# A change to a kernel

A Trainium2 kernel in Tile. Each change is traced through the code before it is run; then its result is given, and at the end why.

## The inputs

From the reference program:

~~~python
kernel_name = 'mk_prb_d1_jaxref_r8_3e673c'
~~~

The reference program's inputs, by name, type and shape:

~~~text
L0_attn_x: float32 [8, 512, 128]
L0_attn_ln_g: float32 [128]
L0_attn_ln_b: float32 [128]
L0_attn_combine_w: float32 [128, 256]
L0_attn_combine_b: float32 [128]
L0_attn_f_in_w: float32 [512, 128]
L0_attn_f_conv_w: float32 [256, 4]
L0_attn_f_conv_b: float32 [256]
L0_attn_f_x_w: float32 [40, 256]
L0_attn_f_dt_w: float32 [256, 8]
L0_attn_f_dt_b: float32 [256]
L0_attn_f_A_log: float32 [256, 16]
L0_attn_f_D: float32 [256]
L0_attn_f_out_w: float32 [128, 256]
L0_attn_b_in_w: float32 [512, 128]
L0_attn_b_conv_w: float32 [256, 4]
L0_attn_b_conv_b: float32 [256]
L0_attn_b_x_w: float32 [40, 256]
L0_attn_b_dt_w: float32 [256, 8]
L0_attn_b_dt_b: float32 [256]
L0_attn_b_A_log: float32 [256, 16]
L0_attn_b_D: float32 [256]
L0_attn_b_out_w: float32 [128, 256]
L0_ffn_router_w: float32 [8, 128]
L0_ffn_gate_w: float32 [8, 352, 128]
L0_ffn_up_w: float32 [8, 352, 128]
L0_ffn_down_w: float32 [8, 128, 352]
~~~

## The kernel

This version passes the check below.

~~~python
from collections import defaultdict
from contextlib import ExitStack
from types import SimpleNamespace
import concourse.bass as bass
import concourse.tile as tile
from concourse import mybir
from concourse._compat import with_exitstack
from concourse.masks import make_identity
F32 = mybir.dt.float32
BF16 = mybir.dt.bfloat16
I32 = mybir.dt.int32
AF = mybir.ActivationFunctionType
ALU = mybir.AluOpType
AX = mybir.AxisListType
P = 128
EPS = 1e-5
DIRS = ("f", "b")
L, D, DI, R, NS, KC, E = 512, 128, 256, 8, 16, 4, 8
NH, NJ = DI // P, L // P
ROWS, ROW_C, ROW_DT = 3 * NS, 64, 96
NX = ROW_DT + R
def columns():
    at, n = {}, 0
    fields = [("ln_g", 1), ("ln_b", 1), ("rout", E)]
    for d in DIRS:
        fields += [
            ((d, k), w) for k, w in (
                ("in", 2 * DI), ("conv_w", NH * KC), ("conv_b", NH), ("A_log", NH * NS),
                ("D", NH), ("x", NH * NX),
            )
        ]
    for d in DIRS:
        fields.append(((d, "out"), DI))
    fields += [("comb", 2 * D), ("dt", 2 * DI), ("comb_b", D)]
    for k, w in fields:
        at[k] = slice(n, n + w)
        n += w
    return at, n
@with_exitstack
def block_kernel(ctx: ExitStack, tc: tile.TileContext, a: dict, out: bass.AP):
    nc = tc.nc
    x = a["x"]
    NB = x.shape[0]
    NT = NB * NJ
    NC = a["expert_w"].shape[2] // (3 * P)
    NK = NT + E - 1
    PS = bass.MemoryType.PSUM
    def pool(name, bufs, **k):
        return ctx.enter_context(tc.tile_pool(name=name, bufs=bufs, **k))
    const, big, tmp = pool("const", 1), pool("big", 1), pool("tmp", 1)
    two, stp, rep, ffn = pool("two", 2), pool("stp", 4), pool("rep", 6), pool("ffn", 4)
    ps_y, ps_b = pool("ps_y", 1, space=PS), pool("ps_b", 4, space=PS)
    ps_mm = pool("ps_mm", 2, space=PS)
    dram = pool("dram", 1, space=bass.MemoryType.DRAM)
    def mm(shape, name):
        return ps_mm.tile(shape, F32, tag="mm", name=name)
    def term(shape, name):
        return ps_b.tile(shape, F32, tag="b", name=name)
    xt = big.tile([P, NT, D], F32, name="xt")
    at, width = columns()
    pk = const.tile([P, width], F32, name="pk")
    cuts = [0, at["f", "conv_w"].start, at["b", "in"].start, at["f", "out"].start, width]
    for b in range(NB):
        nc.sync.dma_start(
            xt[:, b * NJ : (b + 1) * NJ, :], x[b].rearrange("(j p) h -> p j h", p=P)
        )
    for lo, hi in zip(cuts, cuts[1:]):
        nc.scalar.dma_start(pk[:, lo:hi], a["pack"][:, lo:hi])
    def halves(k, n):
        return pk[:, at[k]].rearrange("p (h n) -> p h n", n=n)
    rout = pk[:, at["rout"]]
    comb = halves("comb", D)
    comb_b = pk[0:1, at["comb_b"]]
    w = {}
    for i, d in enumerate(DIRS):
        w[d, "in"] = pk[:, at[d, "in"]]
        w[d, "out"] = pk[:, at[d, "out"]]
        w[d, "dt"] = halves("dt", DI)[ROW_DT : NX + 1, i, :]
        for k, n in (("conv_w", KC), ("conv_b", 1), ("A_log", NS), ("D", 1), ("x", NX)):
            w[d, k] = halves((d, k), n)
    eps = const.tile([P, 1], F32, name="eps")
    nc.gpsimd.memset(eps, EPS)
    ident = const.tile([P, P], F32, name="ident")
    make_identity(nc, ident)
    exch = const.tile([P, P], F32, name="exch")
    nc.gpsimd.memset(exch, 0.0)
    nc.gpsimd.affine_select(
        out=exch, in_=exch, compare_op=ALU.not_equal, fill=1.0,
        base=-(P - 1), pattern=[[1, P]], channel_multiplier=1,
    )
    cdt = const.tile([P, L], F32, name="cdt")
    nc.gpsimd.memset(cdt[ROW_DT:], 1.0)
    before = const.tile([P, P], F32, name="before")
    nc.gpsimd.memset(before, 1.0)
    nc.gpsimd.affine_select(
        out=before, in_=before, compare_op=ALU.is_gt, fill=0.0,
        base=0, pattern=[[1, P]], channel_multiplier=-1,
    )
    ones = const.tile([P, P], F32, name="ones")
    nc.gpsimd.memset(ones, 1.0)
    ramp = const.tile([P, NK + 1], F32, name="ramp")
    nc.gpsimd.iota(
        ramp, pattern=[[1, NK + 1]], base=0, channel_multiplier=0,
        allow_small_or_imprecise_dtypes=True,
    )
    desc = const.tile([P, E], F32, name="desc")
    nc.gpsimd.iota(
        desc, pattern=[[-1, E]], base=E, channel_multiplier=0,
        allow_small_or_imprecise_dtypes=True,
    )
    sel = const.tile([ROWS, NS, P], BF16, name="sel")
    zero = const.tile([P, D], F32, name="zero")
    nc.gpsimd.memset(zero, 0.0)
    def weights(d, di):
        A = const.tile([P, NH, NS], F32, name=f"{d}_A")
        nc.scalar.activation(A, w[d, "A_log"], AF.Exp)
        nc.vector.tensor_scalar_mul(A, A, -1.0)
        w[d, "A"] = A
        dd = const.tile([P, NH, P], F32, name=f"{d}_dd")
        for h in range(NH):
            nc.gpsimd.tensor_scalar_mul(dd[:, h, :], ident, w[d, "D"][:, h, :])
        w[d, "dd"] = dd
    def selector():
        nc.gpsimd.memset(sel, 0.0)
        for k in range(3):
            nc.gpsimd.affine_select(
                out=sel, in_=sel, compare_op=ALU.not_equal, fill=1.0,
                base=-k * NS, pattern=[[-1, NS], [0, P]], channel_multiplier=1,
            )
    def project_weights(d, di):
        mo = const.tile([P, NH, D], F32, name=f"{d}_mo")
        p = mm([P, NH, D], f"pm_{d}")
        for h in range(NH):
            nc.tensor.matmul(
                p[:, h, :], w[d, "out"][:, h * P : (h + 1) * P], comb[:, di, :],
                start=True, stop=True,
            )
        nc.scalar.copy(mo, p)
        w[d, "mo"] = mo
    mv = const.tile([P, NT, 2], F32, name="mv")
    rs = const.tile([P, NT], F32, name="rs")
    rs2 = const.tile([P, NT], F32, name="rs2")
    var = const.tile([P, NT], F32, name="var")
    nw = const.tile([P, NT], F32, name="nw")
    xn = {}
    more = const.tile([P, NT], F32, name="more")
    less = const.tile([P, NT], F32, name="less")
    both = const.tile([P, NT], F32, name="both")
    off = const.tile([P, NT], F32, name="off")
    def stats(t):
        st = two.tile([P, 6], F32, tag="st", name=f"st_{t}", bufs=4)
        nc.vector.bn_stats(st, xt[:, t, :])
        nc.vector.bn_aggr(mv[:, t, :], st)
    def inverse_root(dst, src, bias):
        nc.scalar.activation(dst, src, AF.Ln, bias=bias)
        nc.scalar.activation(dst, dst, AF.Exp, scale=-0.5)
    def newton(dst, src, tmp_):
        nc.vector.tensor_mul(tmp_, dst, dst)
        nc.vector.tensor_mul(tmp_, tmp_, src)
        nc.vector.tensor_scalar(tmp_, tmp_, -0.5, 1.5, ALU.mult, ALU.add)
        nc.vector.tensor_mul(dst, dst, tmp_)
    def roots(lo, hi):
        k = slice(lo, hi)
        nc.vector.tensor_scalar_add(var[:, k], mv[:, k, 1], EPS)
        yield
        inverse_root(rs[:, k], mv[:, k, 1], eps)
        yield
        newton(rs[:, k], var[:, k], nw[:, k])
        nc.vector.tensor_mul(var[:, k], rs[:, k], rs[:, k])
        nc.vector.tensor_mul(var[:, k], var[:, k], mv[:, k, 1])
        nc.vector.tensor_scalar_add(var[:, k], var[:, k], EPS)
        yield
        inverse_root(rs2[:, k], var[:, k], 0.0)
        yield
        newton(rs2[:, k], var[:, k], nw[:, k])
        nc.vector.tensor_mul(both[:, k], rs[:, k], rs2[:, k])
        nc.vector.scalar_tensor_tensor(
            off[:, k], mv[:, k, 0], -1.0, both[:, k], ALU.mult, ALU.mult
        )
        nc.vector.scalar_tensor_tensor(
            less[:, k], mv[:, k, 0], -1.0, rs[:, k], ALU.mult, ALU.mult
        )
        nc.vector.tensor_scalar_add(more[:, k], rs[:, k], 1.0)
    def first_norm(t):
        if t % 8 == 0:
            xn[t // 8] = ffn.tile([P, 8, D], F32, tag="we", name=f"xn_{t}", bufs=5)
        nc.scalar.activation(
            xn[t // 8][:, t % 8, :], xt[:, t, :], AF.Identity,
            bias=less[:, t : t + 1], scale=rs[:, t : t + 1],
        )
    GROUP = 4
    M = {}
    def logits(b):
        if b == 0:
            room = ffn.tile([P, GROUP * NC * P], F32, tag="g", name="room", bufs=1)
            for i, k in enumerate(("pl", "hot", "num", "rank")):
                M[k] = room[:, i * NT * E : (i + 1) * NT * E]
            M["past"] = room[:, 4 * NT * E :]
            for k in ("pl", "hot", "rank"):
                M[k] = M[k].rearrange("p (t e) -> p t e", e=E)
        p = M["pt", b] = mm([P, L], f"pt_{b}")
        for j in range(NJ):
            nc.tensor.transpose(
                p[:, j * P : (j + 1) * P], xn[b // 2][:, b % 2 * NJ + j, :], ident
            )
    def turned(b):
        M["xnT", b] = two.tile([P, L], F32, name=f"xnT_{b}", tag="xnT", bufs=1)
        nc.scalar.copy(M["xnT", b], M["pt", b])
    def logits_mm(b):
        p = M["pl", b] = mm([P, NJ, E], f"pl_{b}")
        for j in range(NJ):
            nc.tensor.matmul(
                p[:, j, :], M["xnT", b][:, j * P : (j + 1) * P], rout, start=True, stop=True
            )
    def logits_end(b):
        nc.scalar.copy(M["pl"][:, b * NJ : (b + 1) * NJ, :], M["pl", b])
    def arrange():
        pl = M["pl"]
        mx = const.tile([P, NT], F32, name="mx")
        nc.vector.tensor_reduce(mx, pl, AX.X, ALU.max)
        hot = M["hot"]
        nc.vector.tensor_tensor(
            hot, pl, mx.unsqueeze(2).to_broadcast([P, NT, E]), ALU.is_equal
        )
        yield
        nc.vector.tensor_mul(hot, hot, desc.unsqueeze(1).to_broadcast([P, NT, E]))
        nc.vector.tensor_reduce(mx, hot, AX.X, ALU.max)
        nc.vector.tensor_tensor(
            hot, hot, mx.unsqueeze(2).to_broadcast([P, NT, E]), ALU.is_equal
        )
        yield
        flat = hot.rearrange("p t e -> p (t e)")
        pr = mm([P, NT, E], "pr_rank")
        nc.tensor.matmul(
            pr.rearrange("p t e -> p (t e)"), before, flat, start=True, stop=True
        )
        pn = mm([P, NT, E], "pn_rank")
        nc.tensor.matmul(
            pn.rearrange("p t e -> p (t e)"), ones, flat, start=True, stop=True
        )
        yield
        num, rank = M["num"].rearrange("p (e t) -> p e t", e=E), M["rank"]
        nc.scalar.copy(num, pn.rearrange("p t e -> p e t"))
        nc.scalar.copy(rank, pr)
        yield
        run = M["pl"].rearrange("p t e -> p (t e)").rearrange("p (e t) -> p e t", e=E)
        for e in range(E):
            nc.vector.tensor_tensor_scan(
                run[:, e, :], ones[:, :NT], num[:, e, :], 0.0, ALU.mult, ALU.add
            )
            if e == E // 2:
                yield
        yield
        steps = const.tile([P, NT], F32, name="steps")
        nc.vector.tensor_scalar_mul(steps, ramp[:, :NT], float(P))
        over = M["past"][:, : E * NT].rearrange("p (e t) -> p e t", e=E)
        nc.vector.tensor_tensor(
            over, run[:, :, NT - 1 : NT].to_broadcast([P, E, NT]),
            steps.unsqueeze(1).to_broadcast([P, E, NT]), ALU.is_gt,
        )
        tiles = const.tile([P, E], F32, name="tiles")
        nc.vector.tensor_reduce(tiles, over, AX.X, ALU.add)
        ends = const.tile([P, E], F32, name="ends")
        nc.vector.tensor_tensor_scan(ends, ones[:, :E], tiles, 0.0, ALU.mult, ALU.add)
        yield
        past = M["past"][:, : (NK + 1) * E].rearrange("p (k e) -> p k e", e=E)
        nc.vector.tensor_tensor(
            past, ramp.unsqueeze(2).to_broadcast([P, NK + 1, E]),
            ends.unsqueeze(1).to_broadcast([P, NK + 1, E]), ALU.is_ge,
        )
        whose = const.tile([P, NK + 1], F32, name="whose")
        nc.vector.tensor_reduce(whose, past, AX.X, ALU.add)
        M["whose"] = const.tile([P, NK + 1], I32, name="whose_i")
        nc.vector.tensor_scalar_min(M["whose"], whose, float(E - 1))
        yield
        nc.vector.tensor_sub(run, run, num)
        nc.vector.tensor_sub(tiles, ends, tiles)
        nc.vector.tensor_scalar_mul(tiles, tiles, float(P))
        nc.vector.tensor_add(run, run, tiles.unsqueeze(2).to_broadcast([P, E, NT]))
        yield
        nc.vector.tensor_add(rank, rank, run.rearrange("p e t -> p t e"))
        nc.vector.tensor_mul(rank, rank, hot)
        nc.vector.tensor_reduce(mx, rank, AX.X, ALU.add)
        M["row"] = const.tile([P, NT], I32, name="row_i")
        nc.vector.tensor_copy(M["row"], mx)
    sorted_in = dram.tile([NK * P, D], F32, name="sorted_in")
    sorted_out = dram.tile([NK * P, D], F32, name="sorted_out")
    def clear():
        nc.sync.dma_start(
            sorted_in.rearrange("(k p) h -> p k h", p=P),
            zero.unsqueeze(1).to_broadcast([P, NK, D]),
        )
    def scatter(t):
        i = nc.gpsimd.indirect_dma_start(
            sorted_in[:, :], bass.IndirectOffsetOnAxis(ap=M["row"][:, t : t + 1], axis=0),
            xn[t // 8][:, t % 8, :], None,
        )
        tc.add_to_no_dep_group("scatter", i.ins)
    def gather(t):
        nc.gpsimd.indirect_dma_start(
            xt[:, t, :], None,
            sorted_out[:, :], bass.IndirectOffsetOnAxis(ap=M["row"][:, t : t + 1], axis=0),
            compute_op=ALU.add,
        )
    T, G = {}, {}
    def expert_load(k):
        e = nc.sync.value_load(M["whose"][0:1, k : k + 1], min_val=0, max_val=E - 1)
        T[k] = ffn.tile([P, 3, NC, P], F32, tag="we", name=f"we_{k}", bufs=5)
        nc.sync.dma_start(
            T[k].rearrange("p g c i -> p (g c i)"),
            a["expert_w"][bass.ds(e, 1), :, :].rearrange("o p k -> p (o k)"),
        )
    def rows_of(ks, t):
        return t[ks[0] * P : (ks[-1] + 1) * P, :].rearrange("(k p) h -> p k h", p=P)
    def tokens_load(ks):
        G[ks[0], "x"] = ffn.tile([P, GROUP, D], F32, tag="xe", name=f"xe_{ks[0]}", bufs=1)
        nc.sync.dma_start(G[ks[0], "x"][:, : len(ks), :], rows_of(ks, sorted_in))
    def expert_in(ks):
        p = G[ks[0], "p"] = mm([P, GROUP, P], f"pxe_{ks[0]}")
        for i in range(len(ks)):
            nc.tensor.transpose(p[:, i, :], G[ks[0], "x"][:, i, :], ident)
    def expert_in_end(ks):
        t = ffn.tile([P, GROUP, P], F32, tag="xeT", name=f"xeT_{ks[0]}", bufs=1)
        nc.scalar.copy(t[:, : len(ks)], G[ks[0], "p"][:, : len(ks)])
        G[ks[0], "xT"] = t
    def expert_mm(ks, i, which):
        p = G[ks[i], which] = mm([P, NC, P], f"pg_{ks[i]}{which}")
        for c in range(NC):
            nc.tensor.matmul(
                p[:, c, :], T[ks[i]][:, which, c, :], G[ks[0], "xT"][:, i, :],
                start=True, stop=True,
            )
    def expert_gate_end(ks, i):
        if i == 0:
            G[ks[0], "g"] = ffn.tile(
                [P, GROUP, NC, P], F32, tag="g", name=f"g_{ks[0]}", bufs=1
            )
        nc.scalar.copy(G[ks[0], "g"][:, i], G[ks[i], 0])
    def expert_silu(ks):
        g = G[ks[0], "g"][:, : len(ks)]
        nc.scalar.activation(g, g, AF.Silu)
    def expert_up_end(ks, i):
        g = G[ks[0], "g"][:, i]
        nc.vector.tensor_mul(g, g, G[ks[i], 1])
    def expert_down(ks):
        p = G[ks[0], "p"] = mm([P, GROUP, D], f"pde_{ks[0]}")
        for i, k in enumerate(ks):
            for c in range(NC):
                nc.tensor.matmul(
                    p[:, i, :], G[ks[0], "g"][:, i, c, :], T[k][:, 2, c, :],
                    start=(c == 0), stop=(c == NC - 1),
                )
    def expert_down_end(ks):
        ye = ffn.tile([P, GROUP, D], F32, tag="ye", name=f"ye_{ks[0]}", bufs=1)
        nc.scalar.copy(ye[:, : len(ks)], G[ks[0], "p"][:, : len(ks)])
        nc.sync.dma_start(rows_of(ks, sorted_out), ye[:, : len(ks)])
    units = [(b, d) for b in range(NB) for d in DIRS]
    S = {}
    C = [{} for _ in units]
    def prepare(v):
        b, d = units[v]
        eng = nc.gpsimd if v else nc.vector
        bank = mm if v else term
        c = C[v]
        cw, cb = w[d, "conv_w"], w[d, "conv_b"]
        def norm():
            S[b] = tmp.tile([P, NJ, D], F32, tag="xm", name=f"xm_{b}")
            for j in range(NJ):
                t = b * NJ + j
                nc.scalar.activation(
                    S[b][:, j, :], xt[:, t, :], AF.Identity,
                    bias=off[:, t : t + 1], scale=both[:, t : t + 1],
                )
        def residual():
            for t in range(b * NJ, (b + 1) * NJ):
                nc.gpsimd.tensor_scalar(
                    xt[:, t, :], xt[:, t, :], more[:, t : t + 1], less[:, t : t + 1],
                    ALU.mult, ALU.add,
                )
        def turn():
            p = c["p"] = bank([P, L], f"ptm_{v}")
            for j in range(NJ):
                dst = p[:, j * P : (j + 1) * P]
                if d == "f":
                    nc.tensor.transpose(dst, S[b][:, j, :], ident)
                else:
                    nc.tensor.matmul(dst, S[b][:, NJ - 1 - j, :], exch, start=True, stop=True)
        def turn_end():
            c["xin"] = tmp.tile([P, L], F32, name=f"xin_{v}", tag="xin")
            nc.scalar.activation(
                c["xin"], c["p"], AF.Identity, bias=pk[:, at["ln_b"]], scale=pk[:, at["ln_g"]]
            )
        def inner(h):
            p = c["pi", h] = bank([P, L], f"pi_{v}{h}")
            nc.tensor.matmul(
                p, w[d, "in"][:, h * P : (h + 1) * P], c["xin"], start=True, stop=True
            )
        def inner_end(h):
            if h == 0:
                c["acc"] = tmp.tile([P, NH, L], F32, tag="q", name=f"acc_{v}")
            nc.scalar.activation(
                c["acc"][:, h, :], c["pi", h], AF.Identity,
                bias=cb[:, h, :], scale=cw[:, h, KC - 1 : KC],
            )
        def conv(h):
            p, acc = c["pi", h], c["acc"]
            for k in range(1, KC):
                nc.vector.scalar_tensor_tensor(
                    acc[:, h, k:], p[:, : L - k], cw[:, h, KC - 1 - k : KC - k],
                    acc[:, h, k:], ALU.mult, ALU.add,
                )
        def gates(k):
            p = c["pz", k] = bank([P, 2, DI], f"pz_{v}{k}")
            for j in range(2):
                t = (k * 2 + j) * P
                nc.tensor.matmul(
                    p[:, j, :], c["xin"][:, t : t + P], w[d, "in"][:, DI:],
                    start=True, stop=True,
                )
        def silu():
            c["z"] = two.tile([P, NJ, DI], F32, tag="z", name=f"z_{v}")
            c["u"] = two.tile([P, NH, L], F32, tag="u", name=f"u_{v}")
            for h in range(NH):
                nc.scalar.activation(c["u"][:, h, :], c["acc"][:, h, :], AF.Silu)
            for k in range(2):
                nc.scalar.activation(c["z"][:, 2 * k : 2 * k + 2, :], c["pz", k], AF.Silu)
        def after_silu():
            nc.scalar.preload_act_table_set("natural_log_exp_and_others")
        def proj():
            p = c["px"] = bank([P, L], f"px_{v}")
            for h in range(NH):
                nc.tensor.matmul(
                    p[:NX], w[d, "x"][:, h, :], c["u"][:, h, :],
                    start=(h == 0), stop=(h == NH - 1),
                )
        def tokens_b():
            p = c["pbt"] = bank([P, NJ, NS], f"pbt_{v}")
            for j in range(NJ):
                nc.tensor.transpose(
                    p[:, j, :], cdt[:NS, j * P : (j + 1) * P], ident[:NS, :NS]
                )
        def proj_end():
            nc.scalar.copy(cdt[:NX], c["px"][:NX])
            c["cd"] = dram.tile([NS, L], F32, tag="cd", name=f"cd_{v}", bufs=3)
            nc.sync.dma_start(c["cd"], cdt[ROW_C : ROW_C + NS])
            c["bc"] = two.tile([ROWS, L], BF16, tag="bc", name=f"bc_{v}")
            c["rest"] = tmp.tile([2 * NS, L], F32, tag="rest", name=f"rest_{v}")
            nc.scalar.copy(c["bc"], c["px"][:ROWS])
        def tokens_b_end():
            c["bt"] = two.tile([P, NJ, NS], F32, tag="bt", name=f"bt_{v}")
            nc.scalar.copy(c["bt"], c["pbt"])
        def split(k):
            m = (2 - k) * NS
            src = c["rest"] if k else cdt
            eng.tensor_sub(c["rest"][:m], src[:m], c["bc"][:m])
        def split_end(k):
            m = (2 - k) * NS
            nc.scalar.copy(c["bc"][:m], c["rest"][:m])
        def steps_of(h):
            p = c["pd", h] = bank([P, L], f"pd_{v}{h}")
            nc.tensor.matmul(
                p, w[d, "dt"][:, h * P : (h + 1) * P], cdt[ROW_DT : NX + 1],
                start=True, stop=True,
            )
        def size(h):
            if h == 0:
                c["q"] = tmp.tile([P, NH, L], F32, tag="q", name=f"q_{v}")
            nc.scalar.activation(c["q"][:, h, :], c["pd", h], AF.Abs)
        def powers():
            q = c["q"]
            nc.scalar.activation(q, q, AF.Exp, scale=-1.0)
            c["ln"] = tmp.tile([P, NH, L], F32, tag="yt", name=f"ln_{v}")
            nc.scalar.activation(c["ln"], q, AF.Ln, bias=1.0)
        def lost():
            c["w"] = tmp.tile([P, NH, L], F32, tag="w", name=f"w_{v}")
            nc.vector.tensor_scalar(c["w"], c["q"], 1.0, 1.0, ALU.add, ALU.subtract)
        def log1p():
            eng.tensor_sub(c["w"], c["q"], c["w"])
            eng.tensor_add(c["w"], c["w"], c["ln"])
        def delta(h):
            if h == 0:
                c["delta"] = two.tile([P, NH, L], F32, tag="delta", name=f"delta_{v}")
            nc.vector.scalar_tensor_tensor(
                c["delta"][:, h, :], c["pd", h], 0.0, c["w"][:, h, :], ALU.max, ALU.add
            )
        def times_u(h):
            if h == 0:
                c["du"] = two.tile([P, NH, L], F32, tag="du", name=f"du_{v}")
            eng.tensor_mul(c["du"][:, h, :], c["delta"][:, h, :], c["u"][:, h, :])
        def tokens_du(h):
            p = c["pdu", h] = bank([P, NJ, P], f"pdu_{v}{h}")
            for j in range(NJ):
                nc.tensor.transpose(
                    p[:, j, :], c["du"][:, h, j * P : (j + 1) * P], ident
                )
        def tokens_du_end(h):
            if h == 0:
                c["dut"] = two.tile([P, NJ, DI], F32, tag="dut", name=f"dut_{v}")
            nc.scalar.copy(c["dut"][:, :, h * P : (h + 1) * P], c["pdu", h])
        do = lambda f, *k: lambda: f(*k)
        if v == 0:
            return SimpleNamespace(**{
                k: f for k, f in locals().items() if callable(f)
            })
        first = [(-1, "ev2", norm), (0, "ev", residual)] if d == "f" else []
        return first + [
            (0, "pe", turn), (1, "ev", turn_end),
            (1, "pe", do(inner, 0)), (2, "ev", do(inner_end, 0)), (2, "dv", do(conv, 0)),
            (2, "pe", do(inner, 1)), (2, "pe", do(gates, 0)),
            (3, "ev", do(inner_end, 1)), (3, "dv", do(conv, 1)), (3, "pe", do(gates, 1)),
            (4, "ev", silu), (4, "ev2", after_silu),
            (4, "pe", proj), (5, "ev", proj_end),
            (5, "pe", do(steps_of, 0)), (5, "pe", tokens_b), (6, "ev", do(size, 0)),
            (6, "ev", tokens_b_end), (6, "pe", do(steps_of, 1)), (7, "ev", do(size, 1)),
            (6, "ev", do(split, 0)), (8, "ev2", do(split_end, 0)),
            (9, "ev2", do(split, 1)), (11, "ev2", do(split_end, 1)),
            (7, "ev", powers), (8, "dv", lost), (9, "ev", log1p),
            (10, "pe", do(steps_of, 0)), (11, "dv", do(delta, 0)),
            (11, "pe", do(steps_of, 1)), (12, "dv", do(delta, 1)),
            (12, "ev", do(times_u, 0)), (13, "ev", do(times_u, 1)),
            (12, "pe", do(tokens_du, 0)), (13, "ev", do(tokens_du_end, 0)),
            (13, "pe", do(tokens_du, 1)), (14, "ev", do(tokens_du_end, 1)),
        ]
    K = defaultdict(dict)
    NSTEP = len(units) * NS
    def part(s):
        u, n = divmod(s, NS)
        return units[u], n, C[u], K[s]
    def decay(s):
        if s >= NSTEP:
            return
        (b, d), n, c, k = part(s)
        k["dA"] = stp.tile([P, NH, L], F32, tag="dA", name=f"dA_{s}")
        for h in range(NH):
            nc.scalar.activation(
                k["dA"][:, h, :], c["delta"][:, h, :], AF.Exp,
                scale=w[d, "A"][:, h, n : n + 1],
            )
        k["cs"] = rep.tile([P, L], F32, tag="cs", name=f"cs_{s}")
        nc.sync.dma_start(k["cs"], c["cd"][n : n + 1, :].to_broadcast([P, L]))
    def scaled(s):
        if s >= NSTEP or s % 2 == 0:
            return
        _, n, c, k = part(s)
        k["dbt"] = two.tile([P, NJ, DI], F32, tag="dbt", name=f"dbt_{s}")
        for j in range(NJ):
            nc.scalar.activation(
                k["dbt"][:, j, :], c["dut"][:, j, :], AF.Copy,
                scale=c["bt"][:, j, n : n + 1],
            )
    def spread(s, h):
        if s >= NSTEP:
            return
        _, n, c, k = part(s)
        k["b", h] = ps_b.tile([P, L], F32, tag="b", name=f"b_{s}{h}")
        if n % 2:
            for j in range(NJ):
                nc.tensor.transpose(
                    k["b", h][:, j * P : (j + 1) * P],
                    k["dbt"][:, j, h * P : (h + 1) * P], ident,
                )
        elif h == 0:
            nc.tensor.matmul(k["b", 0], sel[:, n, :], c["bc"], start=True, stop=True)
    def product(s, h):
        if s >= NSTEP or s % 2:
            return
        _, n, c, k = part(s)
        nc.vector.tensor_mul(k["b", h], c["du"][:, h, :], k["b", 0])
    def scan(s, h):
        _, n, c, k = part(s)
        if h == 0:
            k["hs"] = stp.tile([P, NH, L], F32, tag="hs", name=f"hs_{s}", bufs=6)
        nc.vector.tensor_tensor_scan(
            k["hs"][:, h, :], k["dA"][:, h, :], k["b", h], 0.0, ALU.mult, ALU.add
        )
    def times_c(s):
        k = K[s]
        nc.gpsimd.tensor_mul(
            k["hs"], k["hs"], k["cs"].unsqueeze(1).to_broadcast([P, NH, L])
        )
    def sum_up(s):
        if not 0 <= s < NSTEP:
            return
        (b, d), n, c, k = part(s)
        if n == 0:
            c["py"] = ps_y.tile([P, NJ, DI], F32, tag="y", name=f"py_{s}")
            for j in range(NJ):
                for h in range(NH):
                    nc.tensor.matmul(
                        c["py"][:, j, h * P : (h + 1) * P],
                        c["u"][:, h, j * P : (j + 1) * P], w[d, "dd"][:, h, :],
                        start=(j % (NJ // 2) == 0 and h == 0), stop=False,
                        skip_group_check=True,
                    )
        for j in range(NJ):
            for h in range(NH):
                nc.tensor.matmul(
                    c["py"][:, j, h * P : (h + 1) * P],
                    k["hs"][:, h, j * P : (j + 1) * P], ident,
                    is_transpose=True, start=False, stop=(n == NS - 1),
                    skip_group_check=True,
                )
        del K[s]
    def conclude(v):
        b, d = units[v]
        c = C[v]
        def gate():
            c["yt"] = tmp.tile([P, NJ, DI], F32, tag="yt", name=f"yt_{v}")
            for k in range(0, NJ, 2):
                nc.vector.tensor_mul(
                    c["yt"][:, k : k + 2], c["py"][:, k : k + 2], c["z"][:, k : k + 2]
                )
        def back(h):
            p = c["pyb", h] = mm([P, L], f"pyb_{v}{h}")
            for j in range(NJ):
                dst = p[:, j * P : (j + 1) * P]
                if d == "f":
                    nc.tensor.transpose(dst, c["yt"][:, j, h * P : (h + 1) * P], ident)
                else:
                    nc.tensor.matmul(
                        dst, c["yt"][:, NJ - 1 - j, h * P : (h + 1) * P], exch,
                        start=True, stop=True,
                    )
        def back_end(h):
            if h == 0:
                c["y"] = tmp.tile([P, NH, L], F32, tag="y", name=f"y_{v}")
            nc.scalar.copy(c["y"][:, h, :], c["pyb", h])
        def project():
            p = c["po"] = mm([P, NJ, D], f"po_{v}")
            for j in range(NJ):
                for h in range(NH):
                    nc.tensor.matmul(
                        p[:, j, :], c["y"][:, h, j * P : (j + 1) * P], w[d, "mo"][:, h, :],
                        start=(h == 0), stop=(d == "b" and h == NH - 1),
                    )
                if d == "f":
                    nc.tensor.matmul(p[:, j, :], ones[0:1, :], comb_b, start=False, stop=True)
        def total():
            xs = xt[:, b * NJ : (b + 1) * NJ, :]
            nc.vector.tensor_add(xs, c["po"], xs)
        do = lambda f, *k: lambda: f(*k)
        return [
            (3, "dv0", gate),
            (3, "pe2", do(back, 0)), (4, "ev", do(back_end, 0)),
            (4, "pe2", do(back, 1)), (5, "ev", do(back_end, 1)),
            (8, "pe2", project), (9, "dv", total),
        ]
    def store(b):
        nc.sync.dma_start(
            out[b].rearrange("(j p) h -> p j h", p=P), xt[:, b * NJ : (b + 1) * NJ, :]
        )
    plan = defaultdict(list)
    def add(step, kind, f):
        plan[step, kind].append(f)
    def run(step, kind):
        for f in plan.pop((step, kind), ()):
            f()
    first = prepare(0)
    for v in range(1, len(units)):
        for n, kind, f in prepare(v):
            add((v - 1) * NS + n, kind, f)
    for v in range(len(units)):
        for n, kind, f in conclude(v):
            add((v + 1) * NS + n, kind, f)
    for t in range(NJ, NT):
        add(t // NJ - 1, "dv", lambda t=t: stats(t))
        add(9 + (t - NJ) // NJ, "ev2", lambda t=t: first_norm(t))
    rest_of = roots(NJ, NT)
    for step, kind in ((6, "dv"), (7, "ev2"), (7, "dv"), (8, "ev2"), (8, "dv")):
        add(step, kind, lambda: next(rest_of, None))
    for t in range(NJ):
        add(0, "ev2", lambda t=t: first_norm(t))
    add(1, "ev", first.residual)
    add(2, "ev2", lambda: weights("b", 1))
    add(8, "pe2", lambda: project_weights("f", 0))
    add(9, "pe2", lambda: project_weights("b", 1))
    for b in range(NB):
        m = (7, 10, 12, 13, 14, 15, NS + 6, NS + 7)[b]
        add(m, "pe2", lambda b=b: logits(b))
        add(m + 1, "ev2", lambda b=b: turned(b))
        add(m + 1, "pe2", lambda b=b: logits_mm(b))
        add(m + 2, "ev2", lambda b=b: logits_end(b))
    o = NS + 10
    order_of = arrange()
    for i, kind in (
        (0, "dv"), (0, "dv"), (1, "dv"), (2, "ev2"), (3, "dv"), (3, "dv"),
        (4, "dv"), (4, "dv"), (5, "dv"), (5, "dv"),
    ):
        add(o + i, kind, lambda: next(order_of, None))
    for i in range(NT):
        add(o + 7 + i * 24 // NT, "ev", lambda i=i: scatter(i))
    begin = 3
    groups = [list(range(k, min(k + GROUP, NK))) for k in range(0, NK, GROUP)]
    for g, ks in enumerate(groups):
        o = (begin + g) * NS
        for i, k in enumerate(ks):
            add(o + 9 + i // 2, "ev", lambda k=k: expert_load(k))
            m = o + (12, 13, 14, 14)[i]
            add(m, "pe2", lambda ks=ks, i=i: expert_mm(ks, i, 0))
            add(m + 1, "ev", lambda ks=ks, i=i: expert_gate_end(ks, i))
            m = o + NS + (6, 7, 7, 8)[i]
            add(m, "pe2", lambda ks=ks, i=i: expert_mm(ks, i, 1))
            add(m + 1, "dv", lambda ks=ks, i=i: expert_up_end(ks, i))
        add(o + 9, "ev", lambda ks=ks: tokens_load(ks))
        add(o + 11, "pe2", lambda ks=ks: expert_in(ks))
        add(o + 12, "ev", lambda ks=ks: expert_in_end(ks))
        add(o + NS + 4, "ev", lambda ks=ks: expert_silu(ks))
        add(o + NS + 9, "pe2", lambda ks=ks: expert_down(ks))
        add(o + NS + 10, "ev", lambda ks=ks: expert_down_end(ks))
    o = (begin + len(groups)) * NS + 11
    for i, b in enumerate((NB - 1, NB - 2, *range(NB - 2))):
        for j in range(NJ):
            add(o + i * NJ + j, "ev", lambda t=b * NJ + j: gather(t))
        add(max(o + (i + 1) * NJ, (2 * b + 2) * NS + 10), "ev", lambda b=b: store(b))
    clear()
    for t in range(NJ):
        stats(t)
    nc.scalar.preload_act_table_set("natural_log_exp_and_others")
    for _ in roots(0, NJ):
        pass
    weights("f", 0)
    selector()
    first.norm()
    first.turn()
    first.turn_end()
    for h in range(NH):
        first.inner(h)
        first.inner_end(h)
        first.conv(h)
    for h in range(NH):
        first.gates(h)
    first.silu()
    first.after_silu()
    first.proj()
    first.proj_end()
    first.tokens_b()
    first.split(0)
    for h in range(NH):
        first.steps_of(h)
        first.size(h)
    first.powers()
    first.lost()
    first.split_end(0)
    first.split(1)
    first.split_end(1)
    first.log1p()
    for h in range(NH):
        first.delta(h)
    AHEAD = 3
    decay(0)
    for h in range(NH):
        first.times_u(h)
    first.tokens_b_end()
    for h in range(NH):
        first.tokens_du(h)
    for h in range(NH):
        spread(0, h)
    product(0, 1)
    product(0, 0)
    decay(1)
    for h in range(NH):
        first.tokens_du_end(h)
    scaled(1)
    for h in range(NH):
        spread(1, h)
    decay(2)
    for s in range(NSTEP + 3):
        run(s, "ev")
        run(s, "ev2")
        decay(s + AHEAD)
        scaled(s + 3)
        run(s, "dv0")
        if s < NSTEP:
            scan(s, 0)
            spread(s + 2, 0)
            product(s + 1, 1)
            scan(s, 1)
            times_c(s)
            spread(s + 2, 1)
        sum_up(s - 3)
        run(s, "dv")
        product(s + 1, 0)
        run(s, "pe")
        run(s, "pe2")
    last = max(s for s, _ in plan)
    for s in range(NSTEP + 3, last + 1):
        for kind in ("ev", "ev2", "dv0", "dv", "pe", "pe2"):
            run(s, kind)
    assert not plan
def kernel(**inputs):
    import numpy as np
    import concourse.bacc as bacc
    from concourse.bass_utils import run_bass_kernel_spmd
    pre, ff = "L0_attn_", "L0_ffn_"
    src = {"x": inputs[pre + "x"]}
    dtype = src["x"].dtype
    at, width = columns()
    pack = np.zeros((P, width), dtype)
    def put(key, v):
        pack[:, at[key]] = np.asarray(v).reshape(P, -1)
    def by_half(v):
        v = np.asarray(v)
        return v.reshape(NH, P, -1).transpose(1, 0, 2)
    put("ln_g", inputs[pre + "ln_g"])
    put("ln_b", inputs[pre + "ln_b"])
    put("rout", np.asarray(inputs[ff + "router_w"]).T)
    put("comb", np.asarray(inputs[pre + "combine_w"]).T.reshape(2, P, D).transpose(1, 0, 2))
    for i, d in enumerate(DIRS):
        v = {k: np.asarray(inputs[f"{pre}{d}_{k}"]) for k in (
            "in_w", "conv_w", "conv_b", "x_w", "dt_w", "dt_b", "A_log", "D", "out_w"
        )}
        put((d, "in"), v["in_w"].T)
        for k in ("conv_w", "conv_b", "A_log", "D"):
            put((d, k), by_half(v[k]))
        put((d, "out"), v["out_w"])
        xw = np.zeros((DI, NX), dtype)
        for k in range(3):
            xw[:, k * NS : (k + 1) * NS] = v["x_w"][R : R + NS].T
        xw[:, ROW_C : ROW_C + NS] = v["x_w"][R + NS :].T
        xw[:, ROW_DT:] = v["x_w"][:R].T
        put((d, "x"), by_half(xw))
        c = slice(at["dt"].start + i * DI, at["dt"].start + (i + 1) * DI)
        pack[ROW_DT:NX, c] = v["dt_w"].T
        pack[NX, c] = v["dt_b"]
    pack[0, at["comb_b"]] = inputs[pre + "combine_b"]
    src["pack"] = pack
    gate, up, down = (np.asarray(inputs[ff + k]) for k in ("gate_w", "up_w", "down_w"))
    n_e, I, H = gate.shape
    n = -(-I // P)
    ew = np.zeros((n_e, P, 3, n, P), gate.dtype)
    ew[:, :, 0].reshape(n_e, P, n * P)[..., :I] = gate.transpose(0, 2, 1)
    ew[:, :, 1].reshape(n_e, P, n * P)[..., :I] = up.transpose(0, 2, 1)
    for c in range(n):
        piece = down[:, :, c * P : (c + 1) * P].transpose(0, 2, 1)
        ew[:, : piece.shape[1], 2, c] = piece
    src["expert_w"] = ew.reshape(n_e, P, -1)
    nc = bacc.Bacc("TRN2", target_bir_lowering=False, num_devices=1)
    arrays, aps = {}, {}
    for name, v in src.items():
        arrays[f"in_{name}"] = v = np.ascontiguousarray(v)
        aps[name] = nc.dram_tensor(
            f"in_{name}", v.shape, mybir.dt.from_np(v.dtype), kind="ExternalInput"
        ).ap()
    out = nc.dram_tensor("out", src["x"].shape, F32, kind="ExternalOutput").ap()
    with tile.TileContext(nc, schedule_with_timeline_sim=True) as tc:
        with tc.manual_schedule():
            block_kernel(tc, aps, out)
    r = run_bass_kernel_spmd(nc, [arrays], core_ids=[0])
    return r.results[0]["out"]
~~~

## The check

Each version is built for the chip and then run in the instruction-level simulator with its race detector on. The run must end, and the outputs must be finite and agree with the reference within bounds. A version can fail by a data race, a semaphore race, a deadlock, NaN or inf, wrong values, a read of memory that it has not written, or a refusal by the build. The simulator fills memory that was never written with NaN and refuses most reads of bytes that still belong to an earlier tile. Tile gives a tile its slot at its first write; tiles of one tag take their slots in the order in which the code first writes them, while other ready work may be reordered; a deadlock over slots is found when the kernel is built. The race detector takes semaphore waits and drains, with what follows from them, as order. Queue order serves between TensorE's matmuls and transposes, except in the row-tile case below; on another engine it does not order a compute instruction's write after an earlier compute instruction's read, whatever the distance. It also counts as data races, when nothing orders them, two engines on one PSUM bank and 32-partition quadrant, reads included; two matmuls from different row tiles of one tiling mode into one bank and quadrant; and two Pool instructions in which different Q7 cores both read or both write the same 16 partitions, the cores being counted from each operand's start partition. A wait on an engine's compute instruction covers its earlier compute instructions. Most reads of SBUF or PSUM bytes last written under another tensor's name are refused, padding included.

## Change 1, to the kernel above

~~~diff
--- before.py
+++ after.py
@@ -502,16 +502,18 @@
             return SimpleNamespace(**{
                 k: f for k, f in locals().items() if callable(f)
             })
-        first = [(-1, "ev2", norm), (0, "ev", residual)] if d == "f" else []
+        first = [(-2, "ev2", norm), (0, "ev", residual)] if d == "f" else []
         return first + [
-            (0, "pe", turn), (1, "ev", turn_end),
-            (1, "pe", do(inner, 0)), (2, "ev", do(inner_end, 0)), (2, "dv", do(conv, 0)),
-            (2, "pe", do(inner, 1)), (2, "pe", do(gates, 0)),
-            (3, "ev", do(inner_end, 1)), (3, "dv", do(conv, 1)), (3, "pe", do(gates, 1)),
+            (-1, "pe", turn), (0, "ev", turn_end),
+            (0, "pe", do(inner, 0)), (0, "pe", do(inner, 1)),
+            (1, "ev", do(inner_end, 0)), (1, "ev", do(inner_end, 1)),
+            (2, "dv", do(conv, 0)), (2, "dv", do(conv, 1)),
+            (2, "pe", do(gates, 0)), (3, "pe", do(gates, 1)),
             (4, "ev", silu), (4, "ev2", after_silu),
             (4, "pe", proj), (5, "ev", proj_end),
-            (5, "pe", do(steps_of, 0)), (5, "pe", tokens_b), (6, "ev", do(size, 0)),
-            (6, "ev", tokens_b_end), (6, "pe", do(steps_of, 1)), (7, "ev", do(size, 1)),
+            (5, "pe", tokens_b), (6, "ev", tokens_b_end),
+            (6, "pe", do(steps_of, 0)), (6, "pe", do(steps_of, 1)),
+            (7, "ev", do(size, 0)), (7, "ev", do(size, 1)),
             (6, "ev", do(split, 0)), (8, "ev2", do(split_end, 0)),
             (9, "ev2", do(split, 1)), (11, "ev2", do(split_end, 1)),
             (7, "ev", powers), (8, "dv", lost), (9, "ev", log1p),
@@ -641,9 +643,9 @@
         do = lambda f, *k: lambda: f(*k)
         return [
             (3, "dv0", gate),
-            (3, "pe2", do(back, 0)), (4, "ev", do(back_end, 0)),
-            (4, "pe2", do(back, 1)), (5, "ev", do(back_end, 1)),
-            (8, "pe2", project), (9, "dv", total),
+            (4, "pe2", do(back, 0)), (5, "ev", do(back_end, 0)),
+            (5, "pe2", do(back, 1)), (6, "ev", do(back_end, 1)),
+            (7, "pe2", project), (8, "dv", total),
         ]
     def store(b):
         nc.sync.dma_start(
@@ -675,12 +677,13 @@
     add(8, "pe2", lambda: project_weights("f", 0))
     add(9, "pe2", lambda: project_weights("b", 1))
     for b in range(NB):
-        m = (7, 10, 12, 13, 14, 15, NS + 6, NS + 7)[b]
+        m = (7, 10, 12, 14, NS + 2, NS + 8, NS + 9, NS + 11)[b]
         add(m, "pe2", lambda b=b: logits(b))
         add(m + 1, "ev2", lambda b=b: turned(b))
-        add(m + 1, "pe2", lambda b=b: logits_mm(b))
-        add(m + 2, "ev2", lambda b=b: logits_end(b))
-    o = NS + 10
+        m = (8, 11, 13, 15, NS + 7, NS + 9, NS + 10, NS + 12)[b]
+        add(m, "pe2", lambda b=b: logits_mm(b))
+        add(m + 1, "ev2", lambda b=b: logits_end(b))
+    o = NS + 13
     order_of = arrange()
     for i, kind in (
         (0, "dv"), (0, "dv"), (1, "dv"), (2, "ev2"), (3, "dv"), (3, "dv"),
@@ -688,7 +691,7 @@
     ):
         add(o + i, kind, lambda: next(order_of, None))
     for i in range(NT):
-        add(o + 7 + i * 24 // NT, "ev", lambda i=i: scatter(i))
+        add(o + 7 + i * 21 // NT, "ev", lambda i=i: scatter(i))
     begin = 3
     groups = [list(range(k, min(k + GROUP, NK))) for k in range(0, NK, GROUP)]
     for g, ks in enumerate(groups):
@@ -698,15 +701,15 @@
             m = o + (12, 13, 14, 14)[i]
             add(m, "pe2", lambda ks=ks, i=i: expert_mm(ks, i, 0))
             add(m + 1, "ev", lambda ks=ks, i=i: expert_gate_end(ks, i))
-            m = o + NS + (6, 7, 7, 8)[i]
+            m = o + NS + (7, 8, 8, 9)[i]
             add(m, "pe2", lambda ks=ks, i=i: expert_mm(ks, i, 1))
             add(m + 1, "dv", lambda ks=ks, i=i: expert_up_end(ks, i))
         add(o + 9, "ev", lambda ks=ks: tokens_load(ks))
         add(o + 11, "pe2", lambda ks=ks: expert_in(ks))
         add(o + 12, "ev", lambda ks=ks: expert_in_end(ks))
         add(o + NS + 4, "ev", lambda ks=ks: expert_silu(ks))
-        add(o + NS + 9, "pe2", lambda ks=ks: expert_down(ks))
-        add(o + NS + 10, "ev", lambda ks=ks: expert_down_end(ks))
+        add(o + NS + 10, "pe2", lambda ks=ks: expert_down(ks))
+        add(o + NS + 11, "ev", lambda ks=ks: expert_down_end(ks))
     o = (begin + len(groups)) * NS + 11
     for i, b in enumerate((NB - 1, NB - 2, *range(NB - 2))):
         for j in range(NJ):
@@ -764,6 +767,7 @@
     for h in range(NH):
         spread(1, h)
     decay(2)
+    run(-1, "pe")
     for s in range(NSTEP + 3):
         run(s, "ev")
         run(s, "ev2")
~~~

### Trace

1. The diff, in order.
   - `first`: `norm` (tag `xm`, 1 buffer) moves from -1 to -2.
   - `turn` moves to (-1,"pe") and `turn_end` to (0,"ev"). Both `inner` move to (0,"pe"), both `inner_end` to (1,"ev"), both `conv` to (2,"dv"). This touches `ps_mm` tag `mm` (2 buffers) and SBUF tags `xin` and `q`.
   - `steps_of` 0 and 1 go to (6,"pe"), both `size` to (7,"ev").
   - `conclude`: `back` at 4 and 5, `back_end` at 5 and 6, `project` 7, `total` 8 (tags `mm`, `yt`, `y`).
   - Logits get two step tables; `o = NS + 13` for `arrange`; scatter spread is 21.
   - Experts: up matmuls at +7,8,8,9, down at +10, its end at +11 (tags `mm`, `we`, `g`, `ye`).
   - A new `run(-1, "pe")` stands before the loop.

2. Negative steps. The loop starts at 0, so are keys below 0 left for `assert not plan`? For v=1, `units[1]` is direction "b", so `first` is empty and only (-1,"pe") `turn` exists; the new call pops it. v=2 has base 16, putting `norm` at 14 and `turn` at 15. Nothing is left over. `turn` of v=1 reads `S[0]`, written by `first.norm()`, and `exch`, both emitted earlier.

3. Tag `xm`, one buffer. `norm` for v=2 writes at 14 "ev2"; `S[0]` was last read by `turn` of v=1 at -1. In general `norm` for even v is at (v-1)·16-2, and the previous reader, `turn` of v-1, is at (v-2)·16-1, 15 steps earlier. Its inputs `off` and `both` come from the last section of `roots(NJ, NT)` at (8,"dv"), before 14. `residual` still follows it at 0.

4. The `mm` slots for one `prepare`, with the order ev, ev2, dv0, dv, pe, pe2.
   - ptm 15pe to 0ev.
   - pi0 and pi1 0pe to 2dv: both slots, so nothing else may be allocated until 2pe.
   - pz0 2pe to 4ev, pz1 3pe to 4ev.
   - px 4pe to 5ev with pyb0 4pe2 to 5ev.
   - pbt 5pe to 6ev with pyb1 5pe2 to 6ev.
   - pd0 and pd1 6pe to 7ev.
   - po 7pe2 to 8dv.
   - Then pd0 10pe to 11dv, pd1 11pe to 12dv, pdu0 12pe to 13ev, pdu1 13pe to 14ev.

   Never more than two live. The moved `back` fits exactly where only px or pbt is live.

5. Logits and early tiles, absolute steps.
   - pt0 7pe2 to 8ev2. At 8pe2 `pm_f` (evacuated inside its function) and pl0 to 9ev2; `pm_b` at 9.
   - pt1 10 to 11ev2 beside pd0; pl1 11 to 12 beside pd1; pt2 12 to 13 beside pdu0; pl2 13 to 14 beside pdu1.
   - pt3 14 to 15; pl3 15pe2 to 16ev2 beside ptm of v=2. Both are gone before pi0 and pi1 at 16pe.
   - pt4 18pe2 to 19ev2 beside pz0, freed before pz1 at 19pe.
   - pl4 23pe2 beside po, both freed in 24. pt5 24 to 25.
   - pl5 and pt6 both at 25pe2, read at 26ev2. pd0 at 26pe with pl6 26pe2 to 27ev2. pt7 27 beside pd1. pl7 28 to 29ev2 beside pdu0.

   No third live tile appears. `xnT` (one buffer) is written at 8, 11, 13, 15, 19, 25, 26, 28 and read at 8, 11, 13, 15, 23, 25, 26, 28. Each write follows the previous read.

6. `xn` availability: `first_norm` for b is at 9+(b-1), "ev2", ending at 15 for b=7; logits for b=1 is at 10, b=2 at 12, b=3 at 14. All follow.

7. `arrange`, o = 29. It reads all of `M["pl"]`; the last `logits_end(7)` is at 29 "ev2", before 29 "dv". Section 3 at 30dv takes two `mm` slots, `pr_rank` and `pn_rank`; pdu1 is freed at 30ev. They are read at 31ev2, before ptm at 31pe. There are nine yields and ten calls, so `row_i` is written by the second call at 34dv. Scatter starts at 36; i=31 adds 31·21//32 = 20, so it ends at 56 "ev". The first `tokens_load` is at 48+9 = 57. `whose_i` comes at 33dv, before `expert_load`. `room`, in tag `g`, is finished at 34, before `g_0` at 61.

8. Expert `mm` tiles. pxe 11pe2 beside pd1; pg 12 beside pdu0, 13 beside pdu1, two at 14, all read by 15ev. Up: 7pe2 beside po, read at 8dv; two at 8pe2 read at 9dv; one at 9pe2 read at 10dv. pde 10pe2 beside pd0 (10pe), read at 11ev; pd0 goes at 11dv, then pd1 and the next pxe. The last `expert_up_end` (10,"dv") precedes `expert_down` (10,"pe2"). Two slots suffice.

9. Tag `we`, 5 buffers. Group g holds four slots, all read last by `expert_down`, now at o+26pe2. The next group loads at o+25, o+25, o+26, o+26 "ev". The second load waits for `expert_down`. Does the stalled sync queue form a cycle? Behind it stand the other loads, `tokens_load`, and the `cs` copies for steps o+28 and o+29. `expert_down` needs PE work through `sum_up(o+23)`, whose `cs` was issued at o+20, and `times_c(o+26)` uses a `cs` issued at o+23. `expert_in` of the next group, which needs `tokens_load`, is at o+27, after. The `cd` store at offset 5 is well before. Nothing ahead of `expert_down` needs a stalled copy, so the wait resolves. The earlier version also had the load one sub-step ahead of its releasing reader; the window is now longer by one step.

10. SBUF tags. `q`: acc now written at 1ev; the previous `q` was last read by `log1p` at offset 9 of the prior unit. `q` is written at 7, after `silu` read acc at 4. `size` entries are listed before `powers` at (7,"ev"), so they are emitted first. `yt`: gate at 3dv0, last read by `back(1)` 5pe2, then `ln` at 7ev. `y`: written 5 and 6, read at 7. `xin`: written 0ev, previous last reader gates(1) at offset 3. `cdt` is written at 5ev and still valid for `steps_of` at 6 and 10.

11. Final ordering. With 8 batches, NK=39 and there are 10 groups, so the gathers start at 13·16+11 = 219. The last `expert_down_end` is at 192+16+11 = 219 "ev", the same key. Is a gather emitted before the store to `sorted_out`? The expert loop calls `add` before the gather loop, and `run` keeps list order, so the store comes first and Tile tracks the dependence. `total` of v=15 is at 264, `store(7)` at 266.

12. Engine legality: no new instructions or operands; GpSimd ops still touch SBUF only, matching the rule in the Trainium skill's PSUM page. Same-bank ACT and DVE reads of pi0 and pi1 are separated by the `acc` dependence.

13. Weighing: no certain fault found. The riskiest change is the longer sync stall of step 9, closed because `expert_down` precedes every consumer of the stalled copies; next is step 11, closed by the add order. The forecast is a pass, with residual risk in slot deadlock.

Verdict before the run: it passes the check (chance of passing: 88 in 100).

### Result

The version passed the check. It also gave the right result on a Trainium2 chip.

## Why change 1 passed

A near version deadlocked:

~~~text
DeadlockException: Deadlock detected!
Tile cs_23_1227 (needed by I-1228, InstDMACopy from kernel.py::542) is waiting for a slot of tag 'cs' of pool 'rep' (bufs=6); all of that tag's slots are held by cs_17_980, cs_18_1022, cs_19_1075, cs_20_1113, cs_21_1142, cs_22_1176.
Tile pl_5_1101 (needed by I-1102, InstMatmult from kernel.py::212) is waiting for a slot of tag 'mm' of pool 'ps_mm' (bufs=2); all of that tag's slots are held by pi_20_1097, pi_21_1099.
If the tiles on a line above must be live at the same time, raise bufs= for their tag or give some of them another tag.
  line 849, in kernel: with tile.TileContext(nc, schedule_with_timeline_sim=True) as tc:
~~~

From that version to this one:

~~~diff
--- before.py
+++ after.py
@@ -678,10 +678,11 @@
     add(9, "pe2", lambda: project_weights("b", 1))
     for b in range(NB):
-        m = (7, 10, 12, 13, 14, 15, NS + 6, NS + 7)[b]
+        m = (7, 10, 12, 14, NS + 2, NS + 8, NS + 9, NS + 11)[b]
         add(m, "pe2", lambda b=b: logits(b))
         add(m + 1, "ev2", lambda b=b: turned(b))
-        add(m + 1, "pe2", lambda b=b: logits_mm(b))
-        add(m + 2, "ev2", lambda b=b: logits_end(b))
-    o = NS + 10
+        m = (8, 11, 13, 15, NS + 7, NS + 9, NS + 10, NS + 12)[b]
+        add(m, "pe2", lambda b=b: logits_mm(b))
+        add(m + 1, "ev2", lambda b=b: logits_end(b))
+    o = NS + 13
     order_of = arrange()
     for i, kind in (
@@ -691,5 +692,5 @@
         add(o + i, kind, lambda: next(order_of, None))
     for i in range(NT):
-        add(o + 7 + i * 24 // NT, "ev", lambda i=i: scatter(i))
+        add(o + 7 + i * 21 // NT, "ev", lambda i=i: scatter(i))
     begin = 3
     groups = [list(range(k, min(k + GROUP, NK))) for k in range(0, NK, GROUP)]
@@ -767,6 +768,5 @@
         spread(1, h)
     decay(2)
-    for kind in ("pe", "ev"):
-        run(-1, kind)
+    run(-1, "pe")
     for s in range(NSTEP + 3):
         run(s, "ev")
~~~

`ps_mm` has two `mm` slots. The change puts both `inner` calls at `(0, "pe")`, and `conv` releases them at `(2, "dv")`. For v=2 that fills both slots from step 16 to step 18, so no other `mm` tile may be first written there.

The near version kept `m = (7, 10, 12, 13, 14, 15, NS + 6, NS + 7)[b]` with `logits_mm` at `m + 1`. For b=5 that is step 16, "pe2", right after the pair. The message names exactly this: `pl_5_1101` waits, `pi_20_1097` and `pi_21_1099` hold.

The cycle is likely this. In step 17 `spread(s + 2, 0)` is queued on TensorE behind the stalled matmul and first-writes `b_190` before `product(s + 1, 1)` first-writes `b_181`. Slots of a tag go in code order, so `product` waits, and behind it `scan(17, 1)`, `times_c(17)` and `conv`. That fits `cs_17_980` still being held.

The passing tables put b=3's `logits_mm` at 15, its `logits_end` at 16 "ev2", and b=4's `logits` at `NS + 2`, after `conv`. Nothing falls at 16 or 17 "pe2". Before the change, `inner(0)` came at 17 "pe", so at 16 "pe2" `pl_5` shared the two slots with `ptm` alone. The deciding rule, slots granted in first-write order, is the stated check's; the counts come from the code.

The trace in hindsight. The forecast was right. Steps 4 and 5 decided it: the `pi` pair fills both slots "until 2pe", and `pl3` is gone before 16 "pe". That is the place where the near version stuck.

Step 9 is false in "one sub-step ahead": at o+25 the load was at "ev" and `expert_down` at "pe2", five kinds apart. Its conclusion stands.

The build and run settle the doubt about the stalled sync queue for this schedule. Step 13 ranked that stall riskiest; the near run points to the `pi` pair.

To carry over. When a schedule edit makes two tiles of a two-buffer PSUM tag live together, list every first write of that tag between their allocation and release, and check whether the releasing instruction sits behind such a write through in-order queues or another tag's slot order.
